# A change to a kernel

A Trainium2 kernel in raw Bass. Each change is traced through the code before it is run; then its result is given, and at the end why.

## The inputs

From the reference program:

~~~python
kernel_name = 'mk_adj_ffn_d1_adj_256_90e4c5'
~~~

The reference program's inputs, by name, type and shape:

~~~text
x: float32 [4096, 256]
adj: float32 [4096, 4096]
L0_gnn_W: float32 [256, 256]
L0_gnn_a: float32 [512]
L0_ffn_Wr: float32 [256, 8]
L0_ffn_br: float32 [8]
L0_ffn_ln_g: float32 [8, 256]
L0_ffn_ln_b: float32 [8, 256]
L0_ffn_W1: float32 [8, 256, 1024]
L0_ffn_b1: float32 [8, 1024]
L0_ffn_W2: float32 [8, 1024, 256]
L0_ffn_b2: float32 [8, 256]
~~~

## The kernel

This version passes the check below. Parts that the changes do not touch are left out, as marked.

~~~python
from contextlib import ExitStack
import concourse.bass as bass
from concourse import mybir
ALU = mybir.AluOpType
ACT = mybir.ActivationFunctionType
F32 = mybir.dt.float32
F16 = mybir.dt.float16
BF16 = mybir.dt.bfloat16
U32 = mybir.dt.uint32
I32 = mybir.dt.int32
P = 128
SLOPE = 0.2
LN_EPS = 1e-5
MASKED = 1.0e15
LOSCALE = 1024.0
DUMP = 256
PSCALE = 1024.0
def build(nc, x, adj, gnn_w, gnn_a, w_r, b_r, ln_g, ln_b, w1, b1, w2, b2, out):
    N, D = x.shape
    E = w_r.shape[1]
    HID = w1.shape[2]
    T = N // P
    KD = D // P
    HC = HID // P
    G = 4
    GJ = T // G
    GW = GJ * P
    HALF = N // 2
    S = 2
    R = S * P
    REGION = N + R
    ROW = D + 4
    RB = 4
    NBATCH = T // RB
    RING = 2 * RB
    XRING = 6
    CHUNKS = 4
    CW = KD * HID // 2
    GS = G - 1
    TS = GS * GJ
    XC = 8
    TC = T // XC
    NB = 2 * N // R
    FT = NB + E - 1
    NSEG = 2 * E
    XR = 4
    assert D == 256 and HID == 1024 and E == 8 and CW == 1024 and T % 4 == 0 and NB % XR == 0
    rows_dram = nc.dram_tensor("rows_dram", [E * REGION, ROW], F32, kind="Internal").ap()
    wsplit_dram = nc.dram_tensor("wsplit_dram", [E * CHUNKS, P, 2 * CW], F16, kind="Internal").ap()
# ... lines 50 to 54 left out
    with ExitStack() as ctx:
        def sb(name, shape, dt, stack=ctx):
            return stack.enter_context(nc.sbuf_tensor(name, shape, dt))
        def sem(name):
            return ctx.enter_context(nc.semaphore(name))
        def row_like(buffer, start, width):
            return buffer[:, start:start + width]
        tp = [ctx.enter_context(nc.psum_tensor(f"tp{u}", [P, GW], F32)) for u in range(2)]
        acc = [ctx.enter_context(nc.psum_tensor(f"acc{u}", [P, 2 * D], F32)) for u in range(2)]
        xt_ps = ctx.enter_context(nc.psum_tensor("xt_ps", [P, 512], F32))
        rt_ps = ctx.enter_context(nc.psum_tensor("rt_ps", [P, 512], F32))
        x1 = [sb(f"x1_{r}", [P, D], F32) for r in range(XRING)]
        ident = sb("ident", [P, P], F32)
        count = sb("count", [P, E], F32)
        iota_e = sb("iota_e", [P, E], F32)
        iota_e1 = sb("iota_e1", [P, E], F32)
        table_e = sb("table_e", [1, FT], I32)
        table_row = sb("table_row", [1, FT], I32)
        tail_row = sb("tail_row", [1, E], I32)
        b2_rep = sb("b2_rep", [P, E * D], F32)
        g_cols = sb("g_cols", [P, E, KD], F32)
        b_cols = sb("b_cols", [P, E, KD], F32)
# ... lines 77 to 82 left out
        sc = [sb(f"sc{u}", [P, N], F32, front) for u in range(2)]
        wh = sb("wh", [P, TS, 2, D], F16, front)
        wh32 = sb("wh32", [P, GJ, D], F32, front)
        pt_hi = [sb(f"pt_hi{g}", [P, GW], F16, front) for g in range(GS)]
# ... lines 87 to 233 left out
        s_wr = sem("w_ready_in_order")
        s_b2 = sem("b2_loaded")
        s_xs = [sem(f"xs_loaded{r}") for r in range(XR)]
        s_wt = sem("ffn_gate_done")
# ... lines 238 to 252 left out
        def chain(eng, sem_, base):
            n = [0]
            def link(ins):
                n[0] += 1
                ins.then_inc(sem_, 1)
                eng.wait_ge(sem_, base + n[0])
            return link, n
        X1 = 4
        TOP = 4
        def halves(t):
            return S if not isinstance(t, int) or t < NB else 1
        def total(t, each):
            return each * S * t if not isinstance(t, int) or t <= NB else each * (S * NB + t - NB)
        def after(o, k, more):
            return XR * o + k + more, (k + more) % XR, o + (k + more) // XR
        def tiles(eng, body):
            for t in range(XR):
                body(t // XR, t % XR)
            with eng.Fori(1, NB // XR - 1) as o:
                for k in range(XR):
                    body(o, k)
            for t in range(NB - XR, FT):
                body(t // XR, t % XR)
        def apart(eng):
            eng.sem_inc(s_apart, 1)
        def within(i, first, last):
            return not isinstance(i, int) or first <= i <= last
        TO = T // 2
        def chunks(chunk):
            for c in range(XC + 1):
                chunk(c, c * TC)
        def in_batch(b):
            return 0 <= b < NBATCH
        def x_tile(i):
            return x_early[:, i, :] if i < T // 2 else x_rest[:, i - T // 2, :]
        @block.sync
        def _(sp):
# ... lines 290 to 297 left out
            def load_adj(i, h):
                sp.dma_start(adj_sb[:, h * HALF:(h + 1) * HALF], adj_tiles[i, :, h * HALF:(h + 1) * HALF]).then_inc(s_adj[h], 16)
            def load_w(e, q):
                src = w1_view[e, q] if q < 2 else w2_view[e, q - 2]
                dst = wf[q]
                if q >= 2:
                    dst = dst.rearrange("p (c d) -> p c d", d=D)
                sp.dma_start(dst, src).then_inc(s_wf[q], 16)
            def store_w(j):
                sp.wait_ge(s_wsp, j + 1)
                sp.dma_start(wsplit_dram[j], wsp[j % CHUNKS][:, :]).then_inc(s_wst[j % CHUNKS], 16)
# ... lines 309 to 316 left out
            def store_x1(n):
                sp.wait_ge(s_x1, X1 * n + 3)
                sp.dma_start(out_view[:, n, :], x1[n % XRING][:, :]).then_inc(s_out, 16)
            def load_x1(n):
                if n >= XRING:
                    sp.wait_ge(s_row, n - XRING + 1)
                    sp.wait_ge(s_out, 16 * (n - XRING + 2))
                sp.dma_start(x1[n % XRING][:, :], x_view[:, n, :]).then_inc(s_xr[n % XRING], 16)
            def tile_step(i):
                e, q = i // CHUNKS, i % CHUNKS
                if i >= CHUNKS:
                    store_x1(i - CHUNKS)
                if i + 1 < T:
                    for h in range(2):
                        sp.wait_ge(s_mk[h], i + 1)
                        load_adj(i + 1, h)
                if i >= 3:
                    store_w(i - 3)
                load_w(e, q)
                load_x1(i)
# ... lines 337 to 340 left out
            for i in range(T):
                tile_step(i)
                if i == CHUNKS:
                    sp.dma_start(b2_rep[:, :], b2.rearrange("(o e) d -> o (e d)", o=1).broadcast_to([P, E * D])).then_inc(s_b2, 16)
            for j in range(T - 3, T):
                store_w(j)
            def load_chunk(j):
                sp.dma_start(w_sb[:, j * 2 * CW:(j + 1) * 2 * CW], wsplit_dram[j]).then_inc(s_we[j // CHUNKS], 16)
# ... lines 349 to 378 left out
        def _(pool):
            pool.memset(ident[:, :], 0.0).then_inc(s_ps, 1)
            pool.memset(tri[:, :], 1.0).then_inc(s_ps, 1)
            pool.memset(half_neg[:, :], -0.5).then_inc(s_ps, 1)
# ... lines 383 to 385 left out
            pool.wait_ge(s_ps, 6)
            pool.affine_select(out=ident[:, :], in_=ident[:, :], compare_op=ALU.not_equal, fill=1.0, base=0,
                               pattern=[[-1, P]], channel_multiplier=1).then_inc(s_pc, 1)
            pool.affine_select(out=tri[:, :], in_=tri[:, :], compare_op=ALU.is_gt, fill=0.0, base=0,
# ... lines 390 to 392 left out
            pool.iota(iota_e[:, :], [[1, E]], base=0, channel_multiplier=0,
                      allow_small_or_imprecise_dtypes=True).then_inc(s_pc, 1)
            pool.iota(iota_e1[:, :], [[1, E]], base=1, channel_multiplier=0,
                      allow_small_or_imprecise_dtypes=True).then_inc(s_pc, 1)
            pool.iota(count[:, :], [[REGION, E]], base=0, channel_multiplier=0,
                      allow_small_or_imprecise_dtypes=True).then_inc(s_pc, 1)
            pool.iota(iota_t[:, :], [[1, FT]], base=0, channel_multiplier=0,
                      allow_small_or_imprecise_dtypes=True).then_inc(s_pc, 1)
            pool.iota(dest[:, :], [[P, T]], base=0, channel_multiplier=1,
                      allow_small_or_imprecise_dtypes=True).then_inc(s_pc, 1)
            for c in range(XC):
                cols = slice(c * TC, (c + 1) * TC)
# ... lines 405 to 408 left out
            def cast_w(e, q):
                if e > 0:
                    pool.wait_ge(s_wst[q], 16 * e)
                src = w1_view[e, q] if q < 2 else w2_view[e, q - 2]
                dst = wsp[q][:, 0:CW]
                if q >= 2:
                    dst = dst.rearrange("p (c d) -> p c d", d=D)
                pool.dma_start(dst, src).then_inc(s_wc[q], 16)
            def w_rest(e, q):
                pool.wait_ge(s_wf[q], 16 * e + 16)
                pool.wait_ge(s_wc[q], 16 * e + 16)
                pool.tensor_tensor(wf[q], wf[q], wsp[q][:, 0:CW], ALU.subtract).then_inc(s_wp, 1)
# ... lines 421 to 429 left out
                pool.tensor_tensor(mr[:, :], m[:, :, 0], r[:, 0:RB], ALU.mult).then_inc(s_mr, 1)
                pool.tensor_tensor(gs[:, :], va[:, 0:RB], r[:, 0:RB], ALU.mult).then_inc(s_mr, 1)
                pool.wait_ge(s_mr, 2 * b + 1)
                pool.tensor_scalar(nb[b % 2][:, :], mr[:, :], -1.0, 0.0, ALU.mult, ALU.add).then_inc(s_nb, 1)
                pool.wait_ge(s_mr, 2 * b + 2)
                pool.tensor_tensor(g2[b % 2][:, :], gs[:, :], r[:, RB:2 * RB], ALU.mult).then_inc(s_g2, 1)
            def gates(b):
                at = RB * (b % 2)
                row = rows[:, at:at + RB, :]
                pool.wait_ge(s_ge, b + 1)
                pool.tensor_scalar(both[:, :], exp_gap[:, :], 1.0, 1.0, ALU.mult, ALU.add).then_inc(s_gt, 1)
                pool.tensor_copy(row[:, :, D], dest[:, RB * b:RB * b + RB]).then_inc(s_meta, 1)
                pool.wait_ge(s_gt, 4 * b + 1)
                pool.tensor_tensor(first[:, :], both[:, :], neg_one[:, :], ALU.pow).then_inc(s_gt, 1)
                pool.wait_ge(s_top2, TOP * b + 3)
                pool.tensor_scalar(row[:, :, D + 3], idxf[:, :, 0], 1.0, 1.0, ALU.mult, ALU.add).then_inc(s_meta, 1)
                pool.wait_ge(s_gt, 4 * b + 2)
                pool.tensor_tensor(row[:, :, D + 1], exp_gap[:, :], first[:, :], ALU.mult).then_inc(s_gt, 1)
                pool.wait_ge(s_gt, 4 * b + 3)
                pool.tensor_tensor(row[:, :, D + 2], first[:, :], row[:, :, D + 1], ALU.subtract).then_inc(s_gt, 1)
            def scatter_rows(b, k):
                pool.wait_ge(s_slot, b + 1)
                pool.wait_ge(s_meta, 2 * b + 2)
                pool.wait_ge(s_gt, 4 * b + 4)
                for c in range(2):
                    pool.indirect_dma_start(
                        out=rows_dram[:, :], out_offset=bass.IndirectOffsetOnAxis(ap=slot[b % 2][:, k, c:c + 1], axis=0),
                        in_=rows[:, RB * (b % 2) + k, :], in_offset=None).then_inc(s_sc[RB * (b % 2) + k], 16)
            def attend(i):
                b, q = (i - 1) // RB - 2, (i - 1) % RB
                if in_batch(b):
                    if q == 0:
                        gates(b)
                    scatter_rows(b, q)
                if i + 1 < T:
                    w_rest((i + 1) // CHUNKS, (i + 1) % CHUNKS)
                if i % RB == 0 and in_batch(i // RB - 1):
                    row_scales(i // RB - 1)
                if i + 2 < T:
                    cast_w((i + 2) // CHUNKS, (i + 2) % CHUNKS)
            cast_w(0, 0)
            cast_w(0, 1)
            w_rest(0, 0)
            for i in range(T + RB + 1):
                attend(i)
            gates(NBATCH - 1)
            for k in range(RB):
                scatter_rows(NBATCH - 1, k)
            for r in range(RING):
                pool.wait_ge(s_sc[r], 32 * T // RING)
            for q in range(CHUNKS):
                pool.wait_ge(s_wst[q], 16 * E)
            pool.wait_ge(s_av, G * T)
            pool.wait_ge(s_tab, 1)
            pool.iota(dump[:, :], [[P, S]], base=N, channel_multiplier=1,
                      allow_small_or_imprecise_dtypes=True).then_inc(s_du, 1)
            pool.wait_ge(s_du, 1)
            def index(t, r, o):
                e = pool.value_load(table_e[0:1, bass.ds(t, 1)], min_val=0, max_val=E - 1)
                pool.wait_ge(s_xs[r], 16 * o + 16)
                apart(pool)
                ns = halves(t)
                for s in range(ns):
                    pool.tensor_scalar(dz[:, s:s + 1], xs[r][:, s, D + 3:D + 4], 0.0, dump[:, s:s + 1], ALU.is_equal,
                                       ALU.mult).then_inc(s_dz, 1)
                pool.tensor_copy(expert[:, :], iota_e1[:, bass.ds(e, 1)]).then_inc(s_ex, 1)
                pool.wait_ge(s_dz, total(t + 1, 1))
                apart(pool)
                for s in range(ns):
                    pool.tensor_scalar(yidx[r][:, s:s + 1], xs[r][:, s, D:D + 1], 1.0, dz[:, s:s + 1], ALU.mult,
                                       ALU.add).then_inc(s_yi, 1)
                pool.wait_ge(s_ex, t + 1)
                apart(pool)
                for s in range(ns):
                    pool.tensor_scalar(dw[:, s:s + 1], xs[r][:, s, D + 3:D + 4], expert[:, 0:1],
                                       xs[r][:, s, D + 2:D + 3], ALU.is_equal, ALU.mult).then_inc(s_dw, 1)
                pool.wait_ge(s_dw, total(t + 1, 1))
                apart(pool)
                pool.tensor_tensor(weight[r][:, 0:ns], xs[r][:, 0:ns, D + 1], dw[:, 0:ns], ALU.add).then_inc(s_wt, 1)
            def scatter_y(t, r):
                pool.wait_ge(s_yi, total(t + 1, 1))
                pool.wait_ge(s_y, t + 1)
                if within(t, 1, FT):
                    pool.wait_ge(s_ysc, total(t, 16))
                apart(pool)
                for s in range(halves(t)):
                    pool.indirect_dma_start(
                        out=out[:, :], out_offset=bass.IndirectOffsetOnAxis(ap=yidx[r][:, s:s + 1], axis=0),
                        in_=y_sb[r % 2][:, s, :], in_offset=None, compute_op=ALU.add).then_inc(s_ysc, 16)
            def ffn(o, k):
                if within(XR * o + k, 0, FT - 3):
                    index(*after(o, k, 2))
                scatter_y(XR * o + k, k)
            index(0, 0, 0)
            index(1, 1, 0)
            pool.wait_ge(s_out, 16 * (T + 1))
            tiles(pool, ffn)
        @block.tensor
        def _(pe):
            pe.wait_ge(s_pc, 8)
            def project_t(i, k4):
                u = k4 % 2
                pe.wait_ge(s_xn, i + 1)
                if within(i, 2, T):
                    pe.wait_ge(s_xnt, i - 1)
                for k in range(KD):
                    m = pe.transpose(tp[u][:, k * P:(k + 1) * P], xn4[k4][:, k * P:(k + 1) * P], ident[:, :])
                m.then_inc(s_xnt_ps, 1)
            def project(i, u):
                pe.wait_ge(s_xnt, i + 1)
                if within(i, 2, T):
                    pe.wait_ge(s_whl, i - 1)
                    pe.wait_ge(s_tr, 2 * i - 2)
                for k in range(KD):
                    pe.matmul(tp[u][:, 512:512 + D + 2], xnt[u][:, k * P:(k + 1) * P], wcat[:, k, :],
                              start=(k == 0), stop=(k == KD - 1))
                for k in range(KD):
                    m = pe.matmul(acc[u][:, 0:P], wa_rep[:, k, :], xnt[u][:, k * P:(k + 1) * P],
                                  start=(k == 0), stop=(k == KD - 1))
                m.then_inc(s_wh, 1)
            def first_steps(c, start):
                for k in range(min(TC, T + 2 - start)):
                    first_step(start + k, k)
            def first_step(i, k):
                u = k % 2
                if within(i, 0, T - 1):
                    project_t(i, k)
                if isinstance(i, int) and i == 1:
                    pe.wait_ge(s_wa, 1)
                if within(i, 1, T):
                    project(i - 1, 1 - u)
            chunks(first_steps)
            def p_transpose(i, u, g):
                if g % 2 == 0:
                    pe.wait_ge(s_e[g // 2], i + 1)
                if g == 0 and i > 0:
                    pe.wait_ge(s_lo, GS * i)
                if g == 1 and i > 0:
                    pe.wait_ge(s_hi, G * i)
                if g > 1:
                    pe.wait_ge(s_lo, GS * i + g - 1)
                for c in range(GJ):
                    m = pe.transpose(tp[g % 2][:, c * P:(c + 1) * P], sc[u][:, (GJ * g + c) * P:(GJ * g + c + 1) * P], ident[:, :])
                m.then_inc(s_t, 1)
            def av(i, u, g):
                o = acc[u][:, 0:D]
                if g < GS:
                    pe.wait_ge(s_lo, GS * i + g + 1)
                else:
                    pe.wait_ge(s_hi, G * i + G)
                if g == 0 and within(i, 2, T):
                    pe.wait_ge(s_x1, X1 * (i - 2) + 3)
                for c in range(GJ):
                    j = GJ * g + c
                    cols = slice(c * P, (c + 1) * P)
                    if g < GS:
                        pe.matmul(o, pt_hi[g][:, cols], wh[:, j, 0, :], start=(j == 0), stop=False)
                        pe.matmul(o, pt_hi[g][:, cols], wh[:, j, 1, :], start=False, stop=False)
                        m = pe.matmul(o, pt_lo[g][:, cols], wh[:, j, 0, :], start=False, stop=False)
                    else:
                        m = pe.matmul(o, pt32[:, cols], wh32[:, c, :], start=False, stop=(c == GJ - 1))
                m.then_inc(s_av, 1)
            def router_t(b, h):
                pe.wait_ge(s_row, RB * b + 2 * h + 2)
                if b + h > 0:
                    pe.wait_ge(s_xlt, 2 * b + h)
                for j in range(2):
                    for k in range(KD):
                        m = pe.transpose(xt_ps[:, (j * KD + k) * P:(j * KD + k + 1) * P],
                                         rows[:, RB * (b % 2) + 2 * h + j, k * P:(k + 1) * P], ident[:, :])
                m.then_inc(s_xlp, 1)
            def router_mm(b, h):
                pe.wait_ge(s_xlt, 2 * b + h + 1)
                if b > 0:
                    pe.wait_ge(s_slot, b)
                for j in range(2):
                    o = rt_ps[:, (2 * h + j) * E:(2 * h + j + 1) * E]
                    for k in range(KD):
                        m = pe.matmul(o, xnt_b[:, (j * KD + k) * P:(j * KD + k + 1) * P], w_r_sb[:, k, :], start=(k == 0),
                                      stop=(k == KD - 1))
                m.then_inc(s_lg, 1)
            def router_pos(b):
                pe.wait_ge(s_oh, b + 1)
                for k in range(RB):
                    o = rt_ps[:, 64 + k * E:64 + (k + 1) * E]
                    pe.matmul(o, tri[:, :], oh[:, k, :], start=True, stop=(k == 0))
                    for j in range(k):
                        pe.matmul(o, ones[:, :], oh[:, j, :], start=False, stop=(j == k - 1))
                for k in range(RB):
                    m = pe.matmul(rt_ps[:, 64 + RB * E:64 + RB * E + E], ones[:, :], oh[:, k, :], start=(k == 0), stop=(k == RB - 1))
                m.then_inc(s_pos, 1)
            def attend(i):
                u, b, q = i % 2, i // RB - 1, i % RB
                now = i < T
                if now:
                    p_transpose(i, u, 0)
                    p_transpose(i, u, 1)
                if 1 <= i <= T:
                    av(i - 1, 1 - u, 2)
                    av(i - 1, 1 - u, 3)
                if in_batch(b) and q == 2:
                    router_t(b, 0)
                if now:
                    p_transpose(i, u, 2)
                    av(i, u, 0)
                if in_batch(b) and q == 2:
                    router_mm(b, 0)
                    router_t(b, 1)
                if in_batch(b) and q == 3:
                    router_pos(b)
                if now:
                    p_transpose(i, u, 3)
                    av(i, u, 1)
                if in_batch(b) and q == 2:
                    router_mm(b, 1)
            pe.wait_ge(s_whl, T)
            for i in range(T + RB):
                attend(i)
            def ffn_t(t, r, o):
                pe.wait_ge(s_xs[r], 16 * o + 16)
                if within(t, 1, FT):
                    pe.wait_ge(s_xg, t)
                ns = halves(t)
                for k in range(KD):
                    for s in range(ns):
                        m = pe.transpose(xt_ps[:, (k * ns + s) * P:(k * ns + s + 1) * P], xs[r][:, s, k * P:(k + 1) * P],
                                         ident[:, :])
                m.then_inc(s_xtp, 1)
            def expert_of(t):
                return pe.value_load(table_e[0:1, bass.ds(t, 1)], min_val=0, max_val=E - 1)
            def up(t):
                e = expert_of(t)
                pe.wait_ge(s_wr, e * CHUNKS + CHUNKS)
                pe.wait_ge(s_xh, t + 1)
                rt = halves(t) * P
                for c in range(HC):
                    if c % (HC // 2) == 0 and within(t, 1, FT):
                        pe.wait_ge(s_ge1, 2 * t - 1 + c // (HC // 2))
                    o = tp[c // 4][:, (c % 4) * rt:(c % 4 + 1) * rt]
                    for k in range(KD):
                        at = e * (CHUNKS * 2 * CW) + k * 2 * CW + c * P
                        w_hi = w_sb[:, bass.ds(at, P)]
                        w_lo = w_sb[:, bass.ds(at + CW, P)]
                        cols = slice(k * rt, (k + 1) * rt)
                        pe.matmul(o, w_hi, x_hi[:, cols], start=(k == 0), stop=False)
                        pe.matmul(o, w_hi, x_lo[:, cols], start=False, stop=False)
                        m = pe.matmul(o, w_lo, x_down[:, cols], start=False, stop=(k == KD - 1))
                    if c % (HC // 2) == HC // 2 - 1:
                        m.then_inc(s_g1, 1)
            def down(t, u):
                e = expert_of(t)
                pe.wait_ge(s_hh, t + 1)
                if within(t, 1, FT):
                    pe.wait_ge(s_yc, total(t, 2))
                ns = halves(t)
                for c in range(HC):
                    w_both = w_blocks[:, bass.ds(e * CHUNKS + 2 + c // 4, 1), :, (c % 4) * D:(c % 4 + 1) * D].rearrange("p a z n -> p (a z) n")
                    w_hi = w_both[:, 0, :]
                    for s in range(ns):
                        pe.matmul(acc[s][:, :], h_hi[u][:, (c * ns + s) * P:(c * ns + s + 1) * P], w_both,
                                  start=(c == 0), stop=False, skip_group_check=True)
                    for s in range(ns):
                        m = pe.matmul(acc[s][:, 0:D], h_lo[u][:, (c * ns + s) * P:(c * ns + s + 1) * P], w_hi,
                                      start=False, stop=(c == HC - 1), skip_group_check=True)
                m.then_inc(s_down, 1)
            pe.wait_ge(s_tab, 1)
            for r in range(RING):
                pe.wait_ge(s_sc[r], 32 * T // RING)
            ffn_t(0, 0, 0)
            ffn_t(1, 1, 0)
            up(0)
            def ffn(o, k):
                t = XR * o + k
                if within(t, 0, FT - 2):
                    up(t + 1)
                if within(t, 0, FT - 3):
                    ffn_t(*after(o, k, 2))
                down(t, k % 2)
            tiles(pe, ffn)
        @block.scalar
        def _(act):
            def mask(n, u, h):
                act.wait_ge(s_adj[h], 16 * (n + 1))
                if within(n, 2, T):
                    act.wait_ge(s_b, n - 1)
                cols = slice(h * HALF, (h + 1) * HALF)
                act.activation(bias_sb[u][:, cols], adj_sb[:, cols], ACT.Relu, bias=big[:, 0:1], scale=-3.0e38).then_inc(s_mk[h], 1)
            def first_steps(c, start):
                if XC - 2 <= c < XC:
                    mask(0, 0, c - XC + 2)
                for k in range(min(TC, T + 2 - start)):
                    first_step(start + k, k % 2)
            def first_step(i, u):
                if within(i, 0, T - 1):
                    act.wait_ge(s_xnt_ps, i + 1)
                    if within(i, 2, T):
                        act.wait_ge(s_wh, i - 1)
                    act.activation(xnt[u], tp[u][:, 0:D], ACT.Copy).then_inc(s_xnt, 1)
                if within(i, 1, T):
                    n, v = i - 1, 1 - u
                    act.wait_ge(s_wh, n + 1)
                    dst = wh32[:, n - TS, :] if n >= TS else wh[:, n, 0, :]
                    act.activation(dst, tp[v][:, 512:512 + D], ACT.Copy).then_inc(s_whh, 1)
                    act.activation(t_row[:, n * P:(n + 1) * P], acc[v][:, 0:P], ACT.Copy, scale=-1.0).then_inc(s_tr, 1)
                    act.activation(t2_row[:, n * P:(n + 1) * P], acc[v][:, 0:P], ACT.Copy, scale=-SLOPE).then_inc(s_tr, 1)
            act.wait_ge(s_ds, 1)
            act.activation(early[:, :], big[:, :], ACT.Copy)
            chunks(first_steps)
            def exps(n, u, h):
                if h == 0:
                    act.wait_ge(s_b, n + 1)
                cols = slice(h * HALF, (h + 1) * HALF)
                act.activation(sc[u][:, cols], sc[u][:, cols], ACT.Exp, bias=mn[u][:, 0:1], scale=-1.0,
                               accum_out=rsum[u][:, h:h + 1]).then_inc(s_e[h], 1)
            def p_hi(i, g):
                act.wait_ge(s_t, G * i + g + 1)
                if within(i, 1, T):
                    act.wait_ge(s_av, G * i + g - 3)
                dst = pt_hi[g] if g < GS else pt32
                act.activation(dst[:, :], tp[g % 2][:, :], ACT.Copy, scale=PSCALE).then_inc(s_hi, 1)
            def normalise(b, k):
                act.wait_ge(s_nb, b + 1)
                if b > 1:
                    act.wait_ge(s_sc[RB * (b % 2) + k], 32 * (b // 2))
                at = RB * (b % 2) + k
                act.activation(rows[:, at, 0:D], x1[(RB * b + k) % XRING][:, :], ACT.Identity, bias=nb[b % 2][:, k:k + 1],
                               scale=rs[b % 2][:, k:k + 1]).then_inc(s_row, 1)
            def gate_exp(b):
                act.wait_ge(s_top, b + 1)
                if b > 0:
                    act.wait_ge(s_gt, 4 * b)
                act.activation(exp_gap[:, :], gap_l[:, :], ACT.Exp).then_inc(s_ge, 1)
            def w_scaled(n):
                q = n % CHUNKS
                act.wait_ge(s_wp, n + 1)
                act.activation(wsp[q][:, CW:2 * CW], wf[q], ACT.Copy, scale=LOSCALE).then_inc(s_wsp, 1)
            def router(b, h):
                act.wait_ge(s_xlp, 2 * b + h + 1)
                if b + h > 0:
                    act.wait_ge(s_lg, 2 * b + h)
                act.activation(xnt_b[:, :], xt_ps[:, :], ACT.Copy).then_inc(s_xlt, 1)
            def attend(i):
                u, b, q = i % 2, i // RB - 1, i % RB
                now = i < T
                ahead = i + 2 < T
                if now:
                    p_hi(i, 0)
                    p_hi(i, 1)
                if ahead:
                    mask(i + 2, u, 0)
                if i + 1 < T:
                    exps(i + 1, 1 - u, 0)
                    exps(i + 1, 1 - u, 1)
                if in_batch(b) and q == 1:
                    for k in range(RB):
                        normalise(b, k)
                if in_batch(b) and q == 2:
                    router(b, 0)
                if now:
                    p_hi(i, 2)
                    w_scaled(i)
                if ahead:
                    mask(i + 2, u, 1)
                if in_batch(b) and q == 2:
                    router(b, 1)
                if now:
                    p_hi(i, 3)
                if in_batch(b) and q == 3:
                    gate_exp(b)
            mask(1, 1, 0)
            mask(1, 1, 1)
            exps(0, 0, 0)
            exps(0, 0, 1)
            for i in range(T + RB):
                attend(i)
            act.wait_ge(s_tail_in, 1)
            for k in range(1, E, 2):
                row = act.value_load(tail_row[0:1, k:k + 1], min_val=0, max_val=E * REGION - R)
                act.dma_start(rows_dram[bass.ds(row, R), :].rearrange("(s p) d -> p s d", p=P),
                              zrow[:, :].rearrange("p (s d) -> p s d", s=S)).then_inc(s_tail, 16)
            def load_x(t, r, o):
                if within(t, XR, FT):
                    act.wait_ge(s_xtp, t - XR + 1)
                    act.wait_ge(s_wt, t - XR + 1)
                row = act.value_load(table_row[0:1, bass.ds(t, 1)], min_val=0, max_val=E * REGION - R)
                ns = halves(t)
                act.dma_start(xs[r][:, 0:ns, :],
                              rows_dram[bass.ds(row, ns * P), :].rearrange("(s p) d -> p s d", p=P)).then_inc(s_xs[r], 16)
            def expert_of(t):
                return act.value_load(table_e[0:1, bass.ds(t, 1)], min_val=0, max_val=E - 1)
            def scaled(t):
                e = expert_of(t)
                act.wait_ge(s_xtp, t + 1)
                if within(t, 1, FT):
                    act.wait_ge(s_xh, t)
                rt = halves(t) * P
                for k in range(KD):
                    ins = act.activation(xg[:, k * rt:(k + 1) * rt], xt_ps[:, k * rt:(k + 1) * rt], ACT.Identity,
                                         bias=b_cols[:, bass.ds(e, 1), k], scale=g_cols[:, bass.ds(e, 1), k])
                ins.then_inc(s_xg, 1)
            def gelu(t, half):
                e = expert_of(t)
                act.wait_ge(s_g1, 2 * t + 1 + half)
                if half == 0 and within(t, 1, FT):
                    act.wait_ge(s_hh, t)
                rt = halves(t) * P
                for c in range(half * HC // 2, (half + 1) * HC // 2):
                    ins = act.activation(hf[:, c * rt:(c + 1) * rt], tp[half][:, (c % 4) * rt:(c % 4 + 1) * rt], ACT.Gelu,
                                         bias=b1_cols[:, bass.ds(e, 1), c])
                ins.then_inc(s_ge1, 1)
            act.wait_ge(s_tab, 1)
            for r in range(RING):
                act.wait_ge(s_sc[r], 32 * T // RING)
            for q in range(CHUNKS):
                act.wait_ge(s_wst[q], 16 * E)
            act.wait_ge(s_tail, 16 * E)
            act.wait_ge(s_av, G * T)
            for t in range(XR):
                load_x(t, t, 0)
            scaled(0)
            scaled(1)
            gelu(0, 0)
            gelu(0, 1)
            def ffn(o, k):
                t = XR * o + k
                if within(t, 0, FT - 2):
                    gelu(t + 1, 0)
                if within(t, 0, FT - 3):
                    scaled(t + 2)
                if within(t, 0, FT - 2):
                    gelu(t + 1, 1)
                if within(t, 0, FT - XR - 1):
                    load_x(*after(o, k, XR))
            tiles(act, ffn)
        @block.vector
        def _(dve):
            link, n = chain(dve, s_ds, 0)
            link(dve.memset(big[:, :], MASKED))
            def project_a():
                dve.wait_ge(s_par, 16 * 2)
                dve.wait_ge(s_pc, 8)
                for k in range(KD):
                    for h in range(2):
                        ins = dve.tensor_tensor_reduce(wjunk[k][:, h * D:(h + 1) * D], wcat[:, k, 0:D], a_rep[:, h, :], 1.0, 0.0,
                                                       ALU.mult, ALU.add, wcat[:, k, D + h:D + h + 1])
                link(ins)
                for k in range(KD):
                    ins = dve.tensor_scalar(wa_rep[:, k, :], ones[:, :], wcat[:, k, D + 1:D + 2], None, ALU.mult)
                ins.then_inc(s_wa, 1)
            def stats(i):
                dve.bn_stats(bst[:, i, :], x_tile(i)).then_inc(s_st, 1)
            def moments(c):
                m, v, g = (buffer[:, c * TC:(c + 1) * TC] for buffer in (mean, var, gap))
                b = bst[:, c * TC:(c + 1) * TC, :]
                dve.wait_ge(s_st, TC * c + TC)
                dve.tensor_tensor(m, b[:, :, 1], b[:, :, 4], ALU.add)
                dve.tensor_tensor(g, b[:, :, 1], b[:, :, 4], ALU.subtract)
                dve.tensor_tensor(v, b[:, :, 2], b[:, :, 5], ALU.add).then_inc(s_mom, 1)
                dve.wait_ge(s_mom, 3 * c + 1)
                dve.scalar_tensor_tensor(out=g, in0=g, scalar=D / 4.0, in1=g, op0=ALU.mult, op1=ALU.mult).then_inc(s_mom, 1)
                dve.wait_ge(s_mom, 3 * c + 2)
                dve.tensor_tensor(v, v, g, ALU.add).then_inc(s_mom, 1)
                dve.wait_ge(s_mom, 3 * c + 3)
                dve.tensor_scalar(v, v, 1.0 / D, None, ALU.mult).then_inc(s_var, 1)
                dve.tensor_scalar(m, m, 0.5, None, ALU.mult).then_inc(s_mean, 1)
            def normalise(i, k):
                if within(i, TC, T):
                    dve.wait_ge(s_xnt_ps, i - TC + 1)
                dve.tensor_scalar(xn4[k][:, :], x_tile(i), mean[:, i:i + 1], rstd[:, i:i + 1],
                                  ALU.subtract, ALU.mult).then_inc(s_xn, 1)
# ... lines 900 to 913 left out
            def first_step(i, k):
                if within(i, 0, T - 3):
                    normalise(i + 2, (k + 2) % TC)
                if within(i, 2, T + 1):
                    n, u = i - 2, k % 2
                    dve.wait_ge(s_whh, n + 1)
                    ins = dve.tensor_copy(s_col[:, n:n + 1], tp[u][:, 512 + D:512 + D + 1])
                    if n < TS:
                        ins = dve.tensor_tensor(wh[:, n, 1, :], tp[u][:, 512:512 + D], wh[:, n, 0, :], ALU.subtract)
                    ins.then_inc(s_whl, 1)
            for c in range(2):
# ... lines 925 to 943 left out
            def scores(n, u, h):
                if within(n, 2, T):
                    dve.wait_ge(s_t, G * (n - 2) + 2 * h + 2)
                cols = slice(h * HALF, (h + 1) * HALF)
                dve.scalar_tensor_tensor(out=sc[u][:, cols], in0=t_row[:, cols], scalar=s_col8[:, bass.ds(n, 1)],
                                         in1=t2_row[:, cols], op0=ALU.add, op1=ALU.min).then_inc(s_c, 1)
            def masked(n, u):
                dve.wait_ge(s_c, 2 * n + 2)
                dve.wait_ge(s_dg, n + 1)
                apart(dve)
                dve.tensor_tensor_reduce(sc[u][:, :], sc[u][:, :], bias_sb[u][:, :], 1.0, 3.0e38,
                                         ALU.add, ALU.min, mn[u][:, 0:1]).then_inc(s_b, 1)
            def diagonal(n, u):
                for h in range(2):
                    dve.wait_ge(s_mk[h], n + 1)
                diag = bias_sb[u][:, n * P:(n + 1) * P]
                dve.tensor_tensor(diag, diag, off_diag[:, :], ALU.mult).then_inc(s_dg, 1)
            def p_lo(i, g):
                dve.wait_ge(s_hi, G * i + g + 1)
                dve.scalar_tensor_tensor(out=pt_lo[g][:, :], in0=tp[g % 2][:, :], scalar=PSCALE, in1=pt_hi[g][:, :],
                                         op0=ALU.mult, op1=ALU.subtract).then_inc(s_lo, 1)
            def row_sum(n, u):
                dve.wait_ge(s_e[1], n + 1)
                dve.tensor_scalar(rinv[:, 0:1], rsum[u][:, 0:1], rsum[u][:, 1:2], PSCALE, ALU.add, ALU.mult).then_inc(s_x1, 1)
            def row_reciprocal(n):
                dve.wait_ge(s_x1, X1 * n + 1)
                dve.reciprocal(rinv[:, 1:2], rinv[:, 0:1]).then_inc(s_x1, 1)
            def add_attention(n, u):
                x = x1[n % XRING]
                dve.wait_ge(s_av, G * n + G)
                dve.wait_ge(s_x1, X1 * n + 2)
                dve.wait_ge(s_xr[n % XRING], 16 * (n // XRING + 1))
                dve.scalar_tensor_tensor(out=x[:, :], in0=acc[u][:, 0:D], scalar=rinv[:, 1:2], in1=x[:, :],
                                         op0=ALU.mult, op1=ALU.add).then_inc(s_x1, 1)
            def stats1(n):
                dve.wait_ge(s_x1, X1 * n + 3)
                dve.bn_stats(bs1[:, :], x1[n % XRING][:, :]).then_inc(s_x1, 1)
            def moments1(n):
                b = n // RB
                dve.wait_ge(s_x1, X1 * n + 4)
                if b > 1:
                    dve.wait_ge(s_nb, b - 1)
                dve.bn_aggr(mv[b % 2][:, n % RB, :], bs1[:, :]).then_inc(s_mv1, 1)
            def each(col, width):
                return col.rearrange("p (k a) -> p k a", a=1).broadcast_to([P, RB, width])
            def every(row):
                return row.rearrange("p (a e) -> p a e", a=1).broadcast_to([P, RB, E])
            def logits(b):
                dve.wait_ge(s_lg, 2 * b + 2)
                dve.wait_ge(s_g2, b + 1)
                dve.tensor_tensor(lg[:, :, :], rt_ps[:, 0:RB * E].rearrange("p (k e) -> p k e", e=E), each(g2[b % 2][:, :], E),
                                  ALU.mult).then_inc(s_lgm, 1)
                dve.wait_ge(s_lgm, 2 * b + 1)
                dve.tensor_tensor(lg[:, :, :], lg[:, :, :], every(b_r_rep[:, :]), ALU.add).then_inc(s_lgm, 1)
            def largest(b):
                dve.wait_ge(s_lgm, 2 * b + 2)
                for k in range(RB):
                    ins = dve.max(top8[:, k, :], lg[:, k, :])
                ins.then_inc(s_top2, 1)
            def experts(b):
                dve.wait_ge(s_top2, TOP * b + 1)
                for k in range(RB):
                    ins = dve.max_index(idx8[:, k, :], top8[:, k, :], lg[:, k, :])
                ins.then_inc(s_top2, 1)
            def keep_top(b):
                if b > 0:
                    dve.wait_ge(s_ge, b)
                    dve.wait_ge(s_meta, 2 * b)
                dve.tensor_tensor(gap_l[:, :], top8[:, :, 1], top8[:, :, 0], ALU.subtract).then_inc(s_top, 1)
                dve.wait_ge(s_top2, TOP * b + 2)
                dve.tensor_copy(idxf[:, :, :], idx8[:, :, 0:2]).then_inc(s_top2, 1)
            def one_hots(b):
                dve.wait_ge(s_top2, TOP * b + 3)
                dve.tensor_tensor(oh1[:, :, :], every(iota_e[:, :]), idxf[:, :, 0:1].broadcast_to([P, RB, E]), ALU.is_equal)
                dve.tensor_tensor(oh2[:, :, :], every(iota_e[:, :]), idxf[:, :, 1:2].broadcast_to([P, RB, E]),
                                  ALU.is_equal).then_inc(s_top2, 1)
                dve.wait_ge(s_top2, TOP * b + 4)
                dve.tensor_tensor(oh[:, :, :], oh1[:, :, :], oh2[:, :, :], ALU.add).then_inc(s_oh, 1)
            def choose_rows(b):
                dve.wait_ge(s_pos, b + 1)
                dve.tensor_tensor(posb[:, :, :], rt_ps[:, 64:64 + RB * E].rearrange("p (k e) -> p k e", e=E), every(count[:, :]),
                                  ALU.add).then_inc(s_next, 1)
                dve.wait_ge(s_next, 3 * b + 1)
                dve.tensor_tensor(count[:, :], rt_ps[:, 64 + RB * E:64 + RB * E + E], count[:, :], ALU.add)
                dve.tensor_tensor(junk[0][:, :, :], oh1[:, :, :], posb[:, :, :], ALU.mult)
                dve.tensor_tensor(junk[1][:, :, :], oh2[:, :, :], posb[:, :, :], ALU.mult).then_inc(s_next, 1)
# ... lines 1030 to 1038 left out
            def attend(i):
                u = i % 2
                v = 1 - u
                now, ahead, behind = i < T, i + 1 < T, 1 <= i <= T
                b, q = i // RB - 1, i % RB
                here = in_batch(b)
                if ahead:
                    diagonal(i + 1, v)
                if behind:
                    row_sum(i - 1, v)
                if ahead:
                    masked(i + 1, v)
                if behind:
                    row_reciprocal(i - 1)
                if now:
                    p_lo(i, 0)
                if here and q == 3:
                    logits(b)
                if now:
                    p_lo(i, 1)
                if here and q == 3:
                    largest(b)
                if i + 2 < T:
                    scores(i + 2, u, 0)
                if here and q == 3:
                    experts(b)
                if behind:
                    add_attention(i - 1, v)
                if here and q == 3:
                    keep_top(b)
                    one_hots(b)
                if behind:
                    stats1(i - 1)
                if q == 0 and in_batch(b - 1):
                    choose_rows(b - 1)
                if behind:
                    moments1(i - 1)
                if now:
                    p_lo(i, 2)
                if i + 2 < T:
                    scores(i + 2, u, 1)
# ... lines 1080 to 1088 left out
            dve.wait_ge(s_slot, NBATCH)
            dve.tensor_copy(tail_row[0:1, :], count[0:1, :]).then_inc(s_tail_in, 1)
            dve.wait_ge(s_t, G * T)
            link, n = chain(dve, s_ds, base)
            cnt, half, pair_n, odd, all_odd, end2, twice = (small[0:1, k * E:(k + 1) * E] for k in range(7))
            size, cum, one, jump_n = (small[0:1, (8 + 2 * k) * E:(10 + 2 * k) * E] for k in range(4))
            as_int = twice.bitcast(I32)
            link(dve.scalar_tensor_tensor(out=cnt, in0=iota_e[0:1, :], scalar=-float(REGION), in1=count[0:1, :], op0=ALU.mult, op1=ALU.add))
            link(dve.tensor_scalar(as_int, cnt, P / 2 - 0.5, 1.0 / P, ALU.add, ALU.mult))
            link(dve.tensor_copy(half, as_int))
# ... lines 1099 to 1133 left out
            link(dve.scalar_tensor_tensor(out=row, in0=place, scalar=float(P), in1=row, op0=ALU.mult, op1=ALU.add))
            link(dve.tensor_scalar(past, row, -1.0, count[0:1, E - 1:E], ALU.mult, ALU.add))
            link(dve.tensor_tensor(past, past, ended[:, NSEG - 1, :], ALU.mult))
            link(dve.tensor_tensor(row, row, past, ALU.add))
# ... lines 1138 to 1143 left out
            def split_x(t):
                dve.wait_ge(s_xg, t + 1)
                if within(t, 1, FT):
                    dve.wait_ge(s_g1, 2 * t)
                cols = slice(0, halves(t) * KD * P)
                dve.tensor_copy(x_hi[:, cols], xg[:, cols]).then_inc(s_xc, 1)
                dve.tensor_scalar(x_down[:, cols], xg[:, cols], 1.0 / LOSCALE, None, ALU.mult).then_inc(s_xc, 1)
                dve.wait_ge(s_xc, 2 * t + 2)
                dve.tensor_tensor(x_lo[:, cols], xg[:, cols], x_hi[:, cols], ALU.subtract).then_inc(s_xh, 1)
            def split_h(t, u):
                dve.wait_ge(s_ge1, 2 * t + 2)
                if within(t, 2, FT):
                    dve.wait_ge(s_down, t - 1)
                cols = slice(0, halves(t) * HC * P)
                dve.tensor_copy(h_hi[u][:, cols], hf[:, cols]).then_inc(s_hc, 1)
                dve.wait_ge(s_hc, t + 1)
                dve.tensor_tensor(h_lo[u][:, cols], hf[:, cols], h_hi[u][:, cols], ALU.subtract).then_inc(s_hh, 1)
            def result(t, r):
# ... lines 1162 to 1167 left out
                for s in range(ns):
                    dve.scalar_tensor_tensor(out=y[:, s, :], in0=acc[s][:, D:2 * D], scalar=1.0 / LOSCALE,
                                             in1=b2_rep[:, bass.ds(e * D, D)], op0=ALU.mult, op1=ALU.add).then_inc(s_yc, 1)
                dve.wait_ge(s_yc, total(t, 2) + ns)
                for s in range(ns):
# ... lines 1173 to 1177 left out
                ins.then_inc(s_y, 1)
            dve.wait_ge(s_b2, 16)
            split_x(0)
            split_x(1)
            split_h(0, 0)
            def ffn(o, k):
                t = XR * o + k
                if within(t, 0, FT - 3):
                    split_x(t + 2)
                if within(t, 0, FT - 2):
                    split_h(t + 1, (k + 1) % 2)
                result(t, k)
            tiles(dve, ffn)
_INS = ["x", "adj", "L0_gnn_W", "L0_gnn_a", "L0_ffn_Wr", "L0_ffn_br", "L0_ffn_ln_g", "L0_ffn_ln_b",
        "L0_ffn_W1", "L0_ffn_b1", "L0_ffn_W2", "L0_ffn_b2"]
def kernel(**inputs):
# ... lines 1194 to 1199 left out
    for name in _INS:
        a = _np.ascontiguousarray(inputs[name])
        arrays[f"in_{name}"] = a
        args.append(nc.dram_tensor(f"in_{name}", a.shape, _mybir.dt.from_np(a.dtype), kind="ExternalInput").ap())
    n, d = inputs["x"].shape
    args.append(nc.dram_tensor("out_0", (n + DUMP, d), _mybir.dt.float32, kind="ExternalOutput").ap())
# ... lines 1206 to 1209 left out
~~~

## The check

Each version is built for the chip and then run in the instruction-level simulator with its race detector on. The run must end, and the outputs must be finite and agree with the reference within bounds. A version can fail by a data race, a semaphore race, a deadlock, NaN or inf, wrong values, a read of memory that it has not written, or a refusal by the build. The simulator fills memory that was never written with NaN and refuses most reads of bytes that still belong to an earlier tile. The race detector takes semaphore waits and drains, with what follows from them, as order. Queue order serves between TensorE's matmuls and transposes, except in the row-tile case below; on another engine it does not order a compute instruction's write after an earlier compute instruction's read, whatever the distance. It also counts as data races, when nothing orders them, two engines on one PSUM bank and 32-partition quadrant, reads included; two matmuls from different row tiles of one tiling mode into one bank and quadrant; and two Pool instructions in which different Q7 cores both read or both write the same 16 partitions, the cores being counted from each operand's start partition. A wait on an engine's compute instruction covers its earlier compute instructions. Most reads of SBUF or PSUM bytes last written under another tensor's name are refused, padding included.

## Change 1, to the kernel above

~~~diff
--- before.py
+++ after.py
@@ -627,6 +627,10 @@
                 if 1 <= i <= T:
                     av(i - 1, 1 - u, 2)
                     av(i - 1, 1 - u, 3)
+                if i == 0:
+                    keep_busy(8, rt_ps)
+                if i == T:
+                    keep_busy(6, tp[0])
                 if in_batch(b) and q == 2:
                     router_t(b, 0)
                 if now:
@@ -642,7 +646,12 @@
                     av(i, u, 1)
                 if in_batch(b) and q == 2:
                     router_mm(b, 1)
+            def keep_busy(count, bank):
+                for _ in range(count):
+                    pe.matmul(bank[:, 0:2 * D], ident[:, :], b2_rep[:, 0:2 * D], start=True, stop=True)
             pe.wait_ge(s_whl, T)
+            pe.wait_ge(s_b2, 16)
+            keep_busy(14, rt_ps)
             for i in range(T + RB):
                 attend(i)
             def ffn_t(t, r, o):
@@ -692,6 +701,7 @@
                         m = pe.matmul(acc[s][:, 0:D], h_lo[u][:, (c * ns + s) * P:(c * ns + s + 1) * P], w_hi,
                                       start=False, stop=(c == HC - 1), skip_group_check=True)
                 m.then_inc(s_down, 1)
+            keep_busy(20, tp[0])
             pe.wait_ge(s_tab, 1)
             for r in range(RING):
                 pe.wait_ge(s_sc[r], 32 * T // RING)
~~~

### Trace

1. The hunks in order.
   - Hunk 1, PE `attend(i)`: 8 matmuls into `rt_ps` at i == 0 and 6 into `tp[0]` at i == T. No semaphore.
   - Hunk 2: defines `keep_busy` (operands `ident`, `b2_rep[:, 0:512]`, output `bank[:, 0:512]`). It adds `pe.wait_ge(s_b2, 16)` and 14 matmuls into `rt_ps` before the attention loop.
   - Hunk 3: 20 matmuls into `tp[0]` after the attention loop, before `pe.wait_ge(s_tab, 1)`.

2. Sizes. `load_w(e, q)` runs with e = i // 4 for i < T and the store loops end at 16 * E per q, so T = 4 * 8 = 32. Then GJ = 8, GW = 1024, and each `tp` holds two banks. `acc`, `xt_ps` and `rt_ps` hold one bank each: 4 + 2 + 1 + 1 = 8 banks. The output is 512 fp32 columns, exactly one bank. `ident` is [128,128] fp32 and `b2_rep` is [128,2048] fp32, both in SBUF. The operands are legal, and no memory is added.

3. Hunk 1 at i == T = 32, on `tp[0]`: could its last readers still be active? Group 2 of tile 31 was transposed into `tp[0]`, then read by ACT `p_hi(31, 2)` and DVE `p_lo(31, 2)`. The `av(31, 1, 2)` just before waits `s_lo >= 3*31+3 = 96`, and `av(31, 1, 3)` waits `s_hi >= 4*31+4 = 128`. Both readers are finished. The same waits cover hunk 3, since no reader of `tp[0]` comes between. `up(0)` follows on PE with `start=True`, in queue order.

4. Hunk 1 at i == 0 and the 14 matmuls of hunk 2, on `rt_ps`: is there a reader? The printed readers are `logits(b)`, after `s_lg >= 2b+2`, and `choose_rows`, after `s_pos >= b+1`. Both increments come from later PE matmuls. The first `router_mm` is at i = 6 and opens each group with `start=True`. Bits left by the filler are therefore cleared. That closes.

5. Is `b2_rep` written before PE reads it? Its writer is the sync DMA that ends `.then_inc(s_b2, 16)`, and the new wait demands the full 16. As the Trainium skill's DMA page says, only the full 16 means that the data landed. The data side is ordered, and one DMA at 16 meets one wait at 16. `ident` is finished under `pe.wait_ge(s_pc, 8)`. The remaining question is when that DMA is issued.

6. Where sync issues it: the loop is `for i in range(T): tile_step(i)` followed by `if i == CHUNKS: sp.dma_start(b2_rep...)`. With CHUNKS = 4, the DMA is behind `tile_step(0)` to `tile_step(4)` in the sync program.
   - Steps 0 to 3 skip the x1 stores, because `if i >= CHUNKS` is false.
   - Step 4 opens with `store_x1(0)`, which runs `sp.wait_ge(s_x1, X1 * 0 + 3)`, that is `s_x1 >= 3`.
   - A wait stops the issuing sequencer, so the b2 DMA cannot be issued before it is met.

7. Who gives `s_x1` its three counts for tile 0? They are `row_sum(0)`, `row_reciprocal(0)` and `add_attention(0)` on DVE. The last waits `s_av >= G*0+G = 4`. The fourth `s_av` increment comes from PE `av(0, 0, 3)`, called in `attend(1)` through `av(i - 1, 1 - u, 3)`. Even the first `s_av` increment needs `av(0, 0, 0)` in `attend(0)`.

8. Could PE reach `attend(0)` first? The added `pe.wait_ge(s_b2, 16)` stands before `for i in range(T + RB): attend(i)`. PE waits at `s_b2` = 0, and `s_av` stays 0. Then `add_attention(0)` cannot run and `s_x1` reaches at most 2. Sync stays in `store_x1(0)`, and the b2 DMA is never issued. This is a closed cycle: PE -> sync -> DVE -> PE.

9. Sync may stop even earlier. `tile_step(i)` waits `s_mk[h] >= i+1` before each adj load. ACT issues `mask(2, 0, 0)` inside `attend(0)`, after `p_hi(0, 0)`, which needs `s_t >= 1` from PE. So `s_mk[0]` stops at 2, and `tile_step(2)` waits for 3. Sync is held at i = 2, before i = 4. Either stop is due to PE not entering the loop.

10. Can an unseen line break the cycle? Parts of the sync block are left out, but the printed b2 DMA accounts for the 16 that DVE also waits for, and the diff moves nothing. In the passing code the only printed wait on `s_b2` is in DVE, after all attention, where no cycle exists.

11. Weighing: the filler matmuls are sound in shape, banks and ordering. The new wait on `s_b2` depends on a DMA that is issued only after attention has progressed, and this holds on every schedule. The forecast is a deadlock at the start of the attention stage, before any other fault could show.

Verdict before the run: it deadlocks (chance of passing: 2 in 100).

### Result

The version deadlocked.

~~~text
DeadlockException: Deadlock detected!
simulate(): machine quiescent with 47 timeline(s) still parked — deadlock:
  core 0 I-13693: parked on SemWait { wait: SyncWait { sync_type: semaphore, id: 146, ant_name: Some("p_transposed"), wait_mode: sem_ge_imm, wait_value: Some(1), wait_reg: None }, receive_overhead_ns: 8 }
  core 0 I-17394: parked on SemWait { wait: SyncWait { sync_type: semaphore, id: 147, ant_name: Some("p_hi_done"), wait_mode: sem_ge_imm, wait_value: Some(1), wait_reg: None }, receive_overhead_ns: 7 }
  core 0 I-2382: parked on SemWait { wait: SyncWait { sync_type: semaphore, id: 207, ant_name: Some("b2_loaded"), wait_mode: sem_ge_imm, wait_value: Some(16), wait_reg: None }, receive_overhead_ns: 29 }
[cut]
~~~

## Trying a fix

Steps 6 to 9 found it: `b2_loaded` parked at 16 is PE's added wait; `p_transposed` and `p_hi_done`, each at 1, are likely `p_hi(0, 0)` and `p_lo(0, 0)`. The message is cut. The b2 load must be issued before any sync wait that needs PE's attention loop.

~~~diff
--- before.py
+++ after.py
@@ -341,5 +341,5 @@
             for i in range(T):
                 tile_step(i)
-                if i == CHUNKS:
+                if i == 0:
                     sp.dma_start(b2_rep[:, :], b2.rearrange("(o e) d -> o (e d)", o=1).broadcast_to([P, E * D])).then_inc(s_b2, 16)
             for j in range(T - 3, T):
~~~

The load now follows `tile_step(0)`, whose printed waits need only `s_mk[h] >= 1`, from `mask(0, 0, h)` in ACT's first stage, before PE reaches `s_b2`. The cycle opens. `b2_rep` has no other printed writer, and `s_b2` still gets one 16. The filler's banks have no open readers by steps 3 and 4. What remains is the left-out lines after `tile_step` and an unseen user of `rt_ps`; both look unlikely to matter. Chance of passing: 90 in 100.

The patched version passed the check.

The pass confirms that the cycle is gone with all 48 filler matmuls and the added wait kept, and raises no fault in `rt_ps` or `tp[0]`; the patched version was not run on a chip. The patch cures the fault. It gives up only the b2 load's later place behind `tile_step(1)` to `tile_step(4)`. `if i == 1` would serve by the printed lines, since `mask(1, 1, h)` precedes ACT's attention loop.

## Why change 1 failed

The rule comes from the code: a wait holds back everything later on its queue, so a load must not stand behind a wait that needs the work it releases. In the kernel before the change, the only printed wait on `s_b2` is DVE's, after attention.

A chip would hang too: the Trainium skill's page on debugging hangs lists unsatisfiable semaphore waits as a cause.

The trace in hindsight. The forecast was right, by the right cause. Steps 6, 7 and 9 decided it, with step 8's point that PE waits before `attend(0)`; step 9 names the first stop, which is `tile_step(2)`.

Step 8's "Sync stays in `store_x1(0)`" is false: by the printed lines sync parks in `tile_step(2)` and never reaches that call. The cycle that closes is therefore PE -> sync -> ACT -> PE, through `s_b2`, `s_mk[0]` and `s_t`, and not the one through DVE that step 8 gives.

The result settles step 10's doubt about unseen sync lines: none broke the cycle. The filler's use of `b2_rep`, `rt_ps` and `tp[0]` remains in the patched version, whose pass agrees with steps 3 to 5.

To carry over. When a wait on a load is added or moved earlier, walk the issuing queue up to that DMA and check that none of its waits, directly or through other engines, needs work behind the new wait.
